# A change to a kernel

A Trainium2 kernel in raw Bass. Each change is traced through the code before it is run; then its result is given, and at the end why.

## The inputs

From the reference program:

~~~python
kernel_name = 'mk_gnn_ffn_d1_gnn_r8_071fa7'
~~~

The reference program's inputs, by name, type and shape:

~~~text
x: float32 [6250, 256]
src: int32 [100000]
dst: int32 [100000]
edge_attr_96: float32 [100000, 96]
L0_gnn_u: float32 [8, 64]
L0_gnn_W1: float32 [608, 1024]
L0_gnn_b1: float32 [1024]
L0_gnn_W2: float32 [1024, 256]
L0_gnn_b2: float32 [256]
L0_ffn_gate_w: float32 [256, 16]
L0_ffn_gate_b: float32 [16]
L0_ffn_w1: float32 [16, 256, 512]
L0_ffn_b1: float32 [16, 512]
L0_ffn_w2: float32 [16, 512, 256]
L0_ffn_b2: float32 [16, 256]
L0_ffn_gamma: float32 [256]
L0_ffn_beta: float32 [256]
~~~

## The kernel

This version passes the check below. Parts that the changes do not touch are left out, as marked.

~~~python
from contextlib import ExitStack
import concourse.bass as bass
from concourse import mybir
ALU = mybir.AluOpType
ACT = mybir.ActivationFunctionType
AX_X = mybir.AxisListType.X
F32 = mybir.dt.float32
I32 = mybir.dt.int32
U32 = mybir.dt.uint32
P = 128
FMAX = 3.4028234663852886e38
EPS = 1e-5
# ... lines 13 to 15 left out
        self.mem, self.at, self.hi = mem, lo, hi
    def take(self, *shape, parts=P, dt=F32):
        n = 1
        for s in shape:
            n *= s
        assert self.at + n <= self.hi, (self.at, n, self.hi)
        ap = self.mem[0:parts, self.at:self.at + n]
        self.at += n + n % 2
        if dt is not F32:
            ap = ap.bitcast(dt)
        if len(shape) > 1:
            names = [f"d{i}" for i in range(len(shape))]
            sizes = {k: v for k, v in zip(names[1:], shape[1:])}
            ap = ap.rearrange(f"p ({' '.join(names)}) -> p {' '.join(names)}", **sizes)
        return ap
class Steps:
    def __init__(self, eng, sem, base=0):
        self.eng, self.sem, self.base, self.n = eng, sem, base, 0
    def mark(self, ins):
        ins.then_inc(self.sem, 1)
        self.n += 1
        return self.n
    def wait(self, n=None):
        self.eng.wait_ge(self.sem, self.base + (self.n if n is None else n))
def in_pairs(eng, n, body, ahead=0, first=0):
    pairs = (n - ahead) // 2
    with eng.Fori(first // 2, pairs) as g:
        body(g * 2, g, 0)
        body(g * 2 + 1, g, 1)
    for i in range(2 * pairs, n):
        body(i, i // 2, i % 2)
def after(i, g, b, n=1):
    return i + n, g + (b + n) // 2, (b + n) % 2
def gnn_moe_kernel(nc, x, dst, edge_attr, u, gW1, gb1, gW2, gb2, gate_w, gate_b,
                   ew1, eb1, ew2, eb2, gamma, beta, out):
    N, D = x.shape
# ... lines 52 to 54 left out
    NX, _, FF = ew1.shape
    NT = 125
    TILES = N // NT
    MACROS = TILES // 2
    M = 2 * NT
    DC, HC, FC = D // P, HID // P, FF // P
# ... lines 61 to 74 left out
    RING = 2 * ST
    LATE = TILES - 4 * ST
    SLOT_TILES = (2 * N - NX) // P + NX
    EW = DC * FF + FC * D
    OB = 5
    EJ = NX * TILES
    KEYS = 8192
    BATCHES = [(0, 1)] + [(m, m + 2) for m in range(1, MACROS - 2, 2)] + [(MACROS - 2, MACROS - 1), (MACROS - 1, MACROS)]
    CB = 4
    DEEP = 4
    HID_U = D + 3 * EF
    LINKS = [(lo, min(lo + 512, SLOTS)) for lo in range(0, SLOTS, 512)]
    assert TILES * NT == N and PIECES * T == E and ROWS * ROWE == E and TILES % ST == 0 and PAD % 2 == 0 and N <= KEYS
# ... lines 88 to 96 stand in the diff
        return t.rearrange("(i p a) d -> i p a d", a=2, p=NT)
    def batch_rows(t, m0, m1):
        return t[m0 * M:m1 * M].rearrange("(i p a) d -> p i a d", a=2, p=NT)
    dst2 = dst.rearrange("(r c) -> r c", c=ROWE)
    dst_rows = dst.rearrange("(q t) -> q t", t=T)
    edges_q = edge_attr.rearrange("(q t) f -> q t f", t=T)
    sum_q = s_sum.rearrange("(q t) f -> q t f", t=T)
    max_q = s_max.rearrange("(q t) f -> q t f", t=T)
    with ExitStack() as ctx:
# ... lines 106 to 115 stand in the diff
        ones = k.take(P)
        zeros = k.take(P)
        numbers = k.take(P)
        b1col = k.take(HC)
        cbias = k.take(HC)
        b2bc = k.take(2, D, parts=NT)
        gammabc = k.take(D, parts=NT)
        betabc = k.take(D, parts=NT)
# ... lines 124 to 126 left out
        epsc = k.take(1)
        node = k.take(TILES, parts=NT)
        below = k.take(TILES, parts=NT)
        heads_seen, rows_seen, rowf, endn, has, cp, rch, tA, tB, tC = (k.take(TILES, parts=NT) for _ in range(10))
        startn = k.take(TILES + 1, parts=NT)
# ... lines 132 to 138 stand in the diff
        Lo = k.take(TILES, NX, parts=NT)
        gatef = k.take(MACROS, parts=1)
# ... lines 141 to 147 stand in the diff
        mean2, dev_2 = (k.take(2, parts=NT) for _ in range(2))
        rstd_2, nmr_2 = (k.take(TILES, parts=NT) for _ in range(2))
        mvc = [k.take(CB, 2, parts=NT) for _ in range(2)]
        statc = [k.take(CB, 6, parts=NT) for _ in range(2)]
        sdc = [k.take(CB, parts=NT) for _ in range(2)]
        rsc = [k.take(CB, parts=NT) for _ in range(2)]
        nmc = [k.take(CB, parts=NT) for _ in range(2)]
        a = Area(mem, KEPT, A1)
        Eb = [a.take(T, EF) for _ in range(2)]
        Sb = a.take(T, EF)
        wexp = mem[:, ROUTE_END:ROUTE_END + NX * EW].rearrange("p (e w) -> p e w", e=NX)
        wexp1 = wexp[:, :, 0:DC * FF].rearrange("p e (c f) -> p e c f", c=DC)
        wexp2 = wexp[:, :, DC * FF:EW].rearrange("p e (c d) -> p e c d", c=FC)
        X2T_AT = ROUTE_END
        EARLY = (A1 - ROUTE_END) // EW
# ... lines 163 to 166 left out
        W2 = a.take(HC, D)
        WORK = a.at
        XR = [a.take(2, D, parts=NT) for _ in range(2)]
        XN = [a.take(2, D, parts=NT) for _ in range(2)]
# ... lines 171 to 183 left out
        X2now = a.take(2, D, parts=NT)
        x2T = a.take(DC, M)
        dropped2 = a.take(D, parts=NT)
# ... lines 187 to 191 left out
        a = Area(mem, WORK + 8 * D, WORK_END)
# ... lines 193 to 203 left out
        a = Area(mem, KEPT, X2T_AT)
# ... lines 205 to 209 left out
        v0 = a.take(2, TILES, parts=NT)
        one_hot = a.at
        OL = [a.take(OB, P, parts=NT) for _ in range(2)]
        OH = [a.take(OB, SLOT_TILES, parts=NT) for _ in range(2)]
        a = Area(mem, one_hot, X2T_AT)
# ... lines 215 to 221 stand in the diff
        YO = [a.take(D) for _ in range(2)]
# ... lines 223 to 230 stand in the diff
        keep = [bank(7, b * 2 * T, (b * 2 + 1) * T) for b in range(2)]
        bound = [bank(7, (b * 2 + 1) * T, (b * 2 + 2) * T) for b in range(2)]
        ld_dst, ld_par, consts, consts_step = sem("ld_dst"), sem("ld_par"), sem("consts_ready"), sem("consts_step")
        mask_step, dve_setup = sem("mask_step"), sem("dve_setup")
        diag_ready, heads_spread, heads_copied, link_step = sem("diag_ready"), sem("heads_spread"), sem("heads_copied"), sem("link_step")
# ... lines 236 to 251 left out
        pick_step = sem("pick_step")
        ix_copied, carried, joined, node_rows = sem("ix_copied"), sem("carried"), sem("joined"), sem("node_rows")
        xr_got = [sem(f"xr_got{i}") for i in range(2)]
        residual_ready, x1_ready = sem("residual_ready"), sem("x1_ready")
        moments2_step, norm2_step, rstd2_ready = sem("moments2_step"), sem("norm2_step"), sem("norm2_rstd_ready")
# ... lines 257 to 266 stand in the diff
        h2_ready, y_psum, y_ready = sem("h2_ready"), sem("y_psum"), sem("y_ready")
# ... lines 268 to 274 stand in the diff
        def hold(eng, sem, value):
            eng.wait_ge(sem, value)
            eng.sem_inc(passed, 1)
        def row(ap, parts):
            return ap.rearrange("(o n) -> o n", o=1).to_broadcast([parts, ap.shape[0]])
# ... lines 280 to 285 left out
        def _(sp):
            sp.dma_start(Dst[:, 1:CHUNKS, :], dst_rows[LASTP:PIECES, :].rearrange("(s p) t -> p s t", p=P)).then_inc(ld_dst, 16)
            sp.dma_start(Dst[PAD:P, 0, :], dst_rows[0:LASTP, :]).then_inc(ld_dst, 16)
            sp.dma_start(Dst[0:PAD, 0, :], dst_rows[0:PAD, :]).then_inc(ld_dst, 16)
            def load_edges(b, lo, first=0):
                for t0, t1 in CUTS:
                    sp.dma_start(Eb[b][first:P, t0:t1, :], edges_q[bass.ds(lo, P - first), t0:t1, :]).then_inc(e_got[b], 16)
            load_edges(0, PIECES - P)
            load_edges(1, PIECES - 2 * P)
            def weight(dst_ap, src):
                sp.dma_start(dst_ap, src).then_inc(ld_w, 16)
            weight(W1x, gW1[0:D, :].rearrange("(c p) h -> p c h", p=P))
            weight(W1a, gW1[D:D + 3 * EF, :].rearrange("(s f) h -> f s h", f=EF))
            weight(W2, gW2.rearrange("(c p) d -> p c d", p=P))
            weight(b2bc, spread(row(gb2, NT), 1, 2))
            weight(betabc, row(beta, NT))
# ... lines 302 to 304 left out
            def edge_chunk(s, g, b):
                sp.wait_ge(sum_scanned, s + 1)
                for t0, t1 in CUTS:
                    sp.dma_start(sum_q[bass.ds(s * P, P), t0:t1, :], Sb[:, t0:t1, :]).then_inc(st_sum, 16)
                sp.wait_ge(max_scanned, s + 1)
                for t0, t1 in CUTS:
                    sp.dma_start(max_q[bass.ds(s * P, P), t0:t1, :], Eb[b][:, t0:t1, :]).then_inc(st_max[b], 16)
                sp.wait_ge(carry_ready, s + 1)
                sp.dma_start(carry[bass.ds(s * P, P)], CR[b].rearrange("p s f -> p (s f)")).then_inc(st_car[b], 16)
                if isinstance(s, int) and s < 2:
                    lo, hi = ((LATE, TILES), (0, LATE))[s]
                    sp.wait_ge(starts_ready, s + 1)
                    sp.dma_start(endn[0:NT - 1, lo:hi], startn[1:NT, lo:hi]).then_inc(ends_got, 16)
                    sp.dma_start(endn[NT - 1:NT, lo:hi], startn[0:1, lo + 1:hi + 1]).then_inc(ends_got, 16)
                sp.wait_ge(st_sum, (s + 2) * 16 * len(CUTS))
                sp.wait_ge(st_max[b], (g + 1) * 16 * len(CUTS))
                sp.wait_ge(st_car[b], (g + 1) * 16)
                sp.sem_inc(chunk_done, 1)
                if isinstance(s, int) and s + 2 == FULL:
                    load_edges(b, 0, PAD)
                elif not isinstance(s, int) or s + 2 < FULL:
# ... lines 326 to 328 left out
            in_pairs(sp, CHUNKS, edge_chunk, ahead=4, first=2)
            def expert_weights(e):
                sp.dma_start(wexp1[:, bass.ds(e, 1)], ew1[bass.ds(e, 1)].rearrange("e (c p) f -> p e c f", p=P)).then_inc(w_loaded, 16)
                sp.dma_start(wexp2[:, bass.ds(e, 1)], ew2[bass.ds(e, 1)].rearrange("e (c p) d -> p e c d", p=P)).then_inc(w_loaded, 16)
            for e in range(EARLY):
                expert_weights(e)
# ... lines 335 to 342 stand in the diff
                m0, m1 = BATCHES[n]
# ... lines 344 to 352 stand in the diff
            sp.wait_ge(yo_stored[1], SLOT_TILES // 2 * 16)
            for n in range(DEEP):
# ... lines 355 to 363 stand in the diff
                sp.dma_start(out[m0 * M:m1 * M].rearrange("(a p) d -> p a d", p=NT), FO[n % 2][:, 0:2 * (m1 - m0)]).then_inc(out_stored[n % 2], 16)
            for b in range(2):
                sp.wait_ge(out_stored[b], (len(BATCHES) + 1 - b) // 2 * 16)
        @block.gpsimd
        def _(pool):
            st = Steps(pool, consts_step)
            st.mark(pool.memset(ident, 0.0))
            st.mark(pool.memset(upper, 1.0))
            st.mark(pool.memset(ones, 1.0))
            st.mark(pool.memset(zeros, 0.0))
            st.mark(pool.memset(epsc, EPS))
            st.mark(pool.memset(rpow, -0.5))
            st.mark(pool.iota(slot_no, pattern=[[P, SLOT_TILES]], base=0, channel_multiplier=1,
                              allow_small_or_imprecise_dtypes=True))
            st.mark(pool.memset(rowbias, 0.5 * ROWS - 1.0))
            st.mark(pool.iota(numbers, pattern=[[1, P]], base=0, channel_multiplier=0,
                              allow_small_or_imprecise_dtypes=True))
            st.mark(pool.iota(node, pattern=[[NT, TILES]], base=0, channel_multiplier=1,
                              allow_small_or_imprecise_dtypes=True))
            st.mark(pool.iota(code, pattern=[[KEYS, 2], [M, MACROS], [1, 2]], base=-2 * KEYS, channel_multiplier=2,
                              allow_small_or_imprecise_dtypes=True))
            st.wait()
# ... lines 386 to 389 left out
            pool.tensor_scalar(below, node, 0.5, None, ALU.subtract).then_inc(below_ready, 1)
            for n in range(GROUPS):
                lo, hi = TILES - (n + 1) * ST, TILES - n * ST
                pool.wait_ge(rows_ready, n + 1)
                for j in range(lo, hi):
# ... lines 395 to 397 left out
                    pool.indirect_dma_start(out=SR[:, slot % RING, :], out_offset=None, in_=dst2,
                                            in_offset=bass.IndirectOffsetOnAxis(rowU[:, j:j + 1], 0)).then_inc(row_got[slot % RING], 16)
            pool.wait_ge(index_ready, 1)
            def gather(i, g, b):
                level = pool.value_load(gatei[0:1, bass.ds(MACROS - 1 - i, 1)], min_val=1, max_val=LEVELS)
                hold(pool, turned, i + 1)
                pool.tensor_copy(IXn[b], IX[:, bass.ds(2 * (MACROS - 1 - i), 2), :]).then_inc(ix_copied, 1)
                pool.wait_ge(ix_copied, i + 1)
                hold(pool, chunk_done, level * LEVEL)
                for lv in range(1, LEVELS + 1):
                    edges, pieces = lv * LEVEL * P * T, lv * LEVEL * P
                    with pool.If(level == lv):
                        for a in range(2):
                            last, before = (bass.IndirectOffsetOnAxis(IXn[b][:, a, n:n + 1], 0) for n in range(2))
                            pool.indirect_dma_start(out=GM[b][:, a, :], out_offset=None, in_=s_max[0:edges], in_offset=last).then_inc(gathered[b], 16)
                            pool.indirect_dma_start(out=GS[b][:, a, :], out_offset=None, in_=s_sum[0:edges], in_offset=last).then_inc(gathered[b], 16)
                            pool.indirect_dma_start(out=GC[b][:, a, :], out_offset=None, in_=carry[0:pieces], in_offset=before).then_inc(gathered[b], 16)
            def cut(i, g, b):
                pool.wait_ge(gathered[b], (g + 1) * 6 * 16)
                pool.wait_ge(joined, i + 1)
                pool.tensor_tensor(diff, GC[b][:, :, EF:2 * EF], GM[b], ALU.subtract).then_inc(diffed, 1)
            def join(i, g, b):
# ... lines 420 to 422 left out
                pool.tensor_tensor(take_p, GM[b], take_p, ALU.mult).then_inc(picked, 1)
                pool.wait_ge(picked, i + 1)
                pool.tensor_tensor(RAW[b][:, :, 1, :], take_c, take_p, ALU.add).then_inc(joined, 1)
            def norm1(i):
# ... lines 427 to 429 left out
                s2.wait()
                s2.mark(pool.tensor_tensor(rstd_1, dev_1, rpow, ALU.pow))
                s2.wait()
                pool.tensor_tensor(nmr_1, mean1, rstd_1, ALU.mult).then_inc(rstd1_ready, 1)
# ... lines 434 to 437 left out
            def norm2(i):
# ... lines 439 to 445 left out
                pool.tensor_tensor(nmr_2[:, at], mean2, rstd_2[:, at], ALU.mult).then_inc(rstd2_ready, 1)
            def residual(i, g, b):
                if not isinstance(i, int) or i:
# ... lines 449 to 454 left out
            def rows_step(i, g, b):
                more = not isinstance(i, int) or i + 1 < MACROS
                norm = not isinstance(i, int) or i >= 1
                if norm:
# ... lines 459 to 464 left out
                if norm:
                    norm2(i - 1)
                if not isinstance(i, int) or i + 2 < MACROS:
                    gather(*after(i, g, b, 2))
            pool.sem_inc(joined, 1)
# ... lines 470 to 474 left out
            rows_step(0, 0, 0)
            rows_step(1, 0, 1)
            pool.wait_ge(index_ready, 2)
            in_pairs(pool, MACROS, rows_step, ahead=3, first=2)
# ... lines 479 to 488 stand in the diff
                                        in_offset=bass.IndirectOffsetOnAxis(slot_now[b], 0)).then_inc(xg_got[b], 16)
# ... lines 490 to 504 stand in the diff
                if n >= 2:
                    pool.wait_ge(f_out, n - 1)
                pool.tensor_tensor(FB[n % 2][:, 0:a], FX1[n % DEEP][:, 0:a], spread(betabc, 1, a), ALU.add).then_inc(f_beta, 1)
            def times_gamma(n):
                a = 2 * (BATCHES[n][1] - BATCHES[n][0])
                pool.wait_ge(f_norm, n + 1)
                pool.tensor_tensor(FN[n % 2][:, 0:a], FN[n % 2][:, 0:a], spread(gammabc, 1, a), ALU.mult).then_inc(f_scaled, 1)
            pool.wait_ge(yo_stored[0], (SLOT_TILES - SLOT_TILES // 2) * 16)
            pool.wait_ge(yo_stored[1], SLOT_TILES // 2 * 16)
            add_beta(0)
            add_beta(1)
            for n in range(len(BATCHES)):
                times_gamma(n)
                if n + 2 < len(BATCHES):
                    add_beta(n + 2)
        @block.scalar
        def _(act):
            def param(dst_ap, src, slow=False):
                act.dma_start(dst_ap, src, allow_slow_non_contiguous=slow).then_inc(ld_par, 16)
# ... lines 524 to 529 left out
            for sm in (x1_st, x2_st):
                act.sem_inc(sm, 16)
# ... lines 532 to 546 left out
            def pick_rows(n):
                lo, hi = TILES - (n + 1) * ST, TILES - n * ST
                act.wait_ge(heads_counted, (n + 1) * ST)
                act.activation(rowf[:, lo:hi], heads_seen[:, lo:hi], ACT.Relu, bias=rowbias, scale=0.5).then_inc(row_step, 1)
                act.wait_ge(row_step, n + 1)
                act.activation(rowU[:, lo:hi], rowf[:, lo:hi], ACT.Identity).then_inc(rows_ready, 1)
# ... lines 553 to 558 left out
            act.activation(HS, ps[0:64, 0:SLOTS], ACT.Identity).then_inc(heads_copied, 1)
            act.wait_ge(u_psum, 1)
            act.activation(u0, bank(4, HC, HC + 1, GF), ACT.Identity).then_inc(u_ready, 1)
# ... lines 562 to 565 left out
            act.activation(cbias, bank(4, 0, HC), ACT.Identity).then_inc(cbias_ready, 1)
            act.wait_ge(eb1_psum, 1)
            act.activation(eb1c.rearrange("p e c -> p (e c)"), bank(3, 0, NX * FC), ACT.Identity).then_inc(eb1_ready, 1)
# ... lines 569 to 574 left out
            def carry_in(i, g, b):
# ... lines 576 to 579 left out
                for a in range(2):
                    act.activation(take_p[:, a, :], diff[:, a, :], ACT.Sign, scale=cp[:, bass.ds(2 * (MACROS - 1 - i) + a, 1)]).then_inc(pick_step, 1)
# ... lines 582 to 584 left out
                act.activation(take_p, take_c, ACT.Identity, bias=ones[0:NT, 0:1], scale=-1.0).then_inc(carried, 1)
            def moments1(i, g, b, part):
                s2 = Steps(act, moments1_step, i * 4)
                if part == 0:
# ... lines 589 to 591 left out
                    for a in range(2):
                        s2.mark(act.activation(dropped2, XR[b][:, a, :], ACT.Identity, scale=-1.0 / D, accum_out=mean1[:, a:a + 1]))
                        s2.wait()
                else:
                    s2.n = 2
                    for a in range(2):
                        s2.mark(act.activation(dropped2, XR[b][:, a, :], ACT.Square, bias=mean1[:, a:a + 1], accum_out=dev_1[:, a:a + 1]))
                        s2.wait()
            def load_x(i, b):
                act.dma_start(XR[b], by_macro(x)[bass.ds(MACROS - 1 - i, 1)]).then_inc(xr_got[b], 16)
            def mask_rows(i, g, b):
                act.wait_ge(joined, i + 2)
                for a in range(2):
                    j = bass.ds(2 * (MACROS - 1 - i) + a, 1)
                    act.activation(NB[b][:, a, 0:2, :], RAW[b][:, a, :, :], ACT.Identity, scale=has[:, j])
                    act.activation(NB[b][:, a, 2, :], RAW[b][:, a, 0, :], ACT.Identity, scale=rch[:, j])
                act.wait_ge(rstd1_ready, i + 1)
                for a in range(2):
                    ins = act.activation(XN[b][:, a, :], XR[b][:, a, :], ACT.Identity, bias=nmr_1[:, a:a + 1], scale=rstd_1[:, a:a + 1])
                ins.then_inc(node_rows, 1)
            def take_turned(i, g, b):
                act.wait_ge(turned, i + 3)
                act.activation(XT[b], bank(0, 0, DC * M).rearrange("p (c n) -> p c n", c=DC), ACT.Identity)
                act.activation(AT[b][:, 0:2, :], bank(1, 0, 2 * M, EF).rearrange("p (s n) -> p s n", s=2), ACT.Identity)
                act.activation(AT[b][:, 2, :], bank(2, 0, M, EF), ACT.Identity).then_inc(turned_out, 1)
            def relu(i, g, hc):
# ... lines 618 to 620 left out
                act.activation(H[:, hc, :], bank(3 + hc % 2, 0, M), ACT.Relu, bias=cbias[:, hc:hc + 1]).then_inc(h_ready, 1)
            def moments2(i, part):
                s2 = Steps(act, moments2_step, i * 4)
                if part == 0:
                    act.wait_ge(x1_ready, i + 1)
                    if not isinstance(i, int) or i:
                        act.wait_ge(rstd2_ready, i)
                    for a in range(2):
                        s2.mark(act.activation(dropped2, GO[:, a, :], ACT.Identity, scale=-1.0 / D, accum_out=mean2[:, a:a + 1]))
                        s2.wait()
                else:
                    s2.n = 2
                    for a in range(2):
                        s2.mark(act.activation(dropped2, GO[:, a, :], ACT.Square, bias=mean2[:, a:a + 1], accum_out=dev_2[:, a:a + 1]))
                        s2.wait()
# ... lines 636 to 641 stand in the diff
                                         scale=rstd_2[:, bass.ds(2 * (MACROS - 1 - i) + a, 1)])
                ins.then_inc(x2_rows, 1)
            def store_x1(i):
                act.wait_ge(x1_ready, i + 1)
# ... lines 646 to 652 stand in the diff
                act.activation(x2T, bank(6, 0, DC * M).rearrange("p (c n) -> p c n", c=DC), ACT.Identity).then_inc(x2_out, 1)
            def take_logits(r):
                act.wait_ge(logits, r + 2)
                act.activation(Lo[:, bass.ds(2 * (MACROS - 1 - r), 2), :], bank(6, 0, 2 * NX, NT).rearrange("p (a e) -> p a e", a=2),
                               ACT.Identity).then_inc(logits_out, 1)
            def take_g(i, g, b):
                act.wait_ge(g_psum, i + 2)
                act.wait_ge(x1_st, (i + 1) * 16)
                for a in range(2):
                    ins = act.activation(GO[:, a, :], bank(5, a * D, (a + 1) * D, NT), ACT.Identity)
                ins.then_inc(g_out, 1)
            def gnn_step(i, g, b):
                more = not isinstance(i, int) or i + 1 < MACROS
                norm = not isinstance(i, int) or i >= 1
                logit = not isinstance(i, int) or i >= 2
                for hc in range(HC):
# ... lines 669 to 674 left out
                    if norm and hc == 4:
                        store_x1(i - 1)
                    if norm and hc in (4, 5):
# ... lines 678 to 681 left out
                    if hc == 4 and (not isinstance(i, int) or i + 2 < MACROS):
# ... lines 683 to 686 left out
                if norm:
# ... lines 688 to 699 left out
            in_pairs(act, MACROS, gnn_step, ahead=3, first=2)
# ... lines 701 to 709 left out
            act.activation(v0[:, 1, :], v0[:, 0, :], ACT.Exp).then_inc(e_gap, 1)
            act.wait_ge(texp_ready, 1)
            def expert_relu(i, g, b):
                e = act.value_load(texp[0:1, bass.ds(i, 1)], min_val=0, max_val=NX - 1)
                act.wait_ge(h1_psum, i + 1)
                act.wait_ge(y_psum, i + 1)
                for c in range(FC):
                    ins = act.activation(hT[b][:, c, :], bank(2 + b, c * P, (c + 1) * P), ACT.Relu,
# ... lines 718 to 732 stand in the diff
                act.activation(sdc[n % 2][:, 0:tiles], mvc[n % 2][:, 0:tiles, 1], ACT.Sqrt, bias=epsc[0:NT]).then_inc(f_sd, 1)
            def last_norm(n):
                m0, m1 = BATCHES[n]
                act.wait_ge(f_stat, n + 1)
# ... lines 737 to 750 stand in the diff
        def _(pe):
            for sm, n in ((turned, 2), (turned_out, 1), (h_ready, 2), (g_psum, 1), (g_out, 1), (logits, 1), (x2_out, 1), (logits_out, 1),
                          (hot_used, 2), (x2_turned, 1), (xt_psum, 2), (xt_ready, 2), (h2_ready, 2), (y_psum, 2), (y_ready, 2)):
                pe.sem_inc(sm, n)
            pe.wait_ge(consts, 1)
# ... lines 756 to 760 left out
            pe.matmul(bank(4, HC, HC + 1, GF), urow, ones[0:1, 0:1], start=True, stop=True).then_inc(u_psum, 1)
            pe.transpose(bank(3, 0, NX * FC), eb1row, ident[0:NX * FC, 0:NX * FC]).then_inc(eb1_psum, 1)
            pe.wait_ge(u_ready, 1)
            pe.matmul(bank(4, 0, HC), b1row, ident[0:HC, 0:HC], start=True, stop=False)
            for hc in range(HC):
                ins = pe.matmul(bank(4, hc, hc + 1), W1u[:, hc * P:(hc + 1) * P], u0, start=False, stop=(hc == HC - 1))
# ... lines 767 to 770 left out
            def turn(i, g, b):
                pe.wait_ge(node_rows, i + 1)
                pe.wait_ge(turned_out, i + 1)
                for a in range(2):
                    for c in range(DC):
                        pe.transpose(bank(0, c * M + a * NT, c * M + (a + 1) * NT), XN[b][:, a, c * P:(c + 1) * P], ident[0:NT, 0:NT])
                    for s in range(3):
                        ins = pe.transpose(bank(1 + s // 2, s % 2 * M + a * NT, s % 2 * M + (a + 1) * NT, EF), NB[b][:, a, s, :], ident[0:NT, 0:NT])
# ... lines 779 to 835 left out
            for kk in range(2):
                def place(n, g, b, kk=kk):
                    pe.wait_ge(oh_ready, n + 1 + kk * (TILES // OB))
# ... lines 839 to 842 left out
            pe.matmul(slots, zeros[0:NT, 0:P], ones[0:NT, 0:SLOT_TILES], start=False, stop=True).then_inc(slots_psum, 1)
            pe.wait_ge(slots_ready, 1)
            pe.wait_ge(texp_ready, 1)
            pe.wait_ge(w_loaded, 2 * NX * 16)
            def turn_slots(i, g, b):
                pe.wait_ge(xg_got[b], (g + 1) * 16)
                pe.wait_ge(xt_ready, i + 1)
                for c in range(DC):
                    ins = pe.transpose(bank(b, c * P, (c + 1) * P), XG[b][:, c * P:(c + 1) * P], ident)
                ins.then_inc(xt_psum, 1)
# ... lines 853 to 855 left out
            def expert1(i, g, b):
                pe.wait_ge(w1_staged, i + 1)
                pe.wait_ge(xt_ready, i + 3)
# ... lines 859 to 863 left out
            def expert2(i, g, b):
                w = weights(i, DC * FF)
                pe.wait_ge(h2_ready, i + 3)
                pe.wait_ge(y_ready, i + 1)
# ... lines 868 to 881 left out
        def _(dve):
            dve.sem_inc(st_sum, 16 * len(CUTS))
            st = Steps(dve, dve_setup)
            def op(ins, then=None):
                st.mark(ins)
                st.wait()
# ... lines 888 to 890 left out
            dve.tensor_tensor(diag.rearrange("p (c n) -> p c n", n=P), spread(ident, 1, CHUNKS), spread(headf, 2, P), ALU.mult).then_inc(diag_ready, 1)
# ... lines 892 to 899 left out
            st.wait()
            op(dve.memset(CT[1][0:32], 0.0))
            op(dve.memset(CT[1][32:64], -FMAX))
            def edges(s, g, b):
# ... lines 904 to 908 left out
                m1 = Steps(dve, mask_step, s * 3)
                m1.mark(dve.tensor_tensor(keep[b][:, 0:T - 1], Dst[:, now, 0:T - 1].rearrange("p o t -> p (o t)"),
                                          Dst[:, now, 1:T].rearrange("p o t -> p (o t)"), ALU.is_equal))
                m1.wait()
                m1.mark(dve.tensor_scalar(bound[b], keep[b], 2.0, -1.0, ALU.mult, ALU.add))
                m1.wait()
                m1.mark(dve.tensor_scalar(bound[b], bound[b], FMAX, None, ALU.mult))
                m1.wait()
# ... lines 917 to 933 left out
                s1.wait()
# ... lines 935 to 938 left out
                s1.wait()
# ... lines 940 to 943 left out
                s1.wait()
                assert s1.n == 22
                dve.sem_inc(carry_ready, 1)
# ... lines 947 to 951 left out
            def index(lo, hi, part):
# ... lines 953 to 956 left out
                dve.sem_inc(starts_ready, 1)
# ... lines 958 to 974 left out
                op(dve.reciprocal(tB[:, c], tA[:, c]))
                op(dve.tensor_tensor(rch[:, c], tB[:, c], has[:, c], ALU.mult))
                dve.sem_inc(index_ready, 1)
            dve.wait_ge(row_counted, TILES - LATE)
            op(dve.memset(startn[:, TILES:TILES + 1], float(E)))
# ... lines 980 to 983 left out
            in_pairs(dve, CHUNKS, edges, first=2)
# ... lines 985 to 989 left out
            for e in range(NX):
                st.mark(dve.memset(ioe[:, :, e:e + 1], float(NX - e)))
            st.mark(dve.memset(keepm, 1.0))
            st.wait()
# ... lines 994 to 996 left out
            def top(O, at):
                op(dve.tensor_reduce(at, Lo, AX_X, ALU.max))
                op(dve.tensor_tensor(Rk, Lo, each_expert(at), ALU.is_equal))
                op(dve.tensor_tensor(Rk, Rk, ioe, ALU.mult))
                op(dve.tensor_reduce(tA, Rk, AX_X, ALU.max))
                op(dve.tensor_tensor(O, Rk, each_expert(tA), ALU.is_equal))
            top(Oa, v0[:, 0, :])
            op(dve.scalar_tensor_tensor(out=Lo.rearrange("p j e -> p (j e)"), in0=Oa.rearrange("p j e -> p (j e)"), scalar=-3.0e38,
                                        in1=Lo.rearrange("p j e -> p (j e)"), op0=ALU.mult, op1=ALU.add))
# ... lines 1006 to 1011 stand in the diff
            op(dve.tensor_tensor_scan(out=incl.rearrange("p e j -> p (e j)"), data0=keepm.rearrange("p e j -> p (e j)"),
                                      data1=tot.rearrange("p e j -> p (e j)"), initial=0.0, op0=ALU.mult, op1=ALU.add))
            op(dve.tensor_scalar(eN, incl[:, :, TILES - 1], 1.0 / P, 0.5 - 0.5 / P, ALU.mult, ALU.add))
            op(dve.tensor_scalar(eN, eN, ROUND, None, ALU.add))
            op(dve.tensor_scalar(eN, eN, ROUND, None, ALU.subtract))
            op(dve.tensor_tensor_scan(out=eI, data0=ones[0:NT, 0:NX], data1=eN, initial=0.0, op0=ALU.mult, op1=ALU.add))
            op(dve.tensor_tensor(eE, eI, eN, ALU.subtract))
            op(dve.tensor_scalar(eE, eE, float(P), None, ALU.mult))
            op(dve.tensor_tensor(tcmp, spread(eI[0:1], 1, SLOT_TILES), spread(numbers[0:1, 0:SLOT_TILES], 2, NX), ALU.is_le))
            op(dve.tensor_reduce(tsum, tcmp, AX_X, ALU.add))
            op(dve.tensor_scalar(tsum, tsum, float(NX - 1), None, ALU.min))
            dve.tensor_copy(texp, tsum).then_inc(texp_ready, 1)
            op(dve.tensor_tensor(incl, incl, tot, ALU.subtract))
            for n in range(2):
                op(dve.tensor_tensor(incl[:, n * NX // 2:(n + 1) * NX // 2, :], incl[:, n * NX // 2:(n + 1) * NX // 2, :],
                                     bank(4 + n, 0, EJ // 2, NT).rearrange("p (e j) -> p e j", j=TILES), ALU.add))
            op(dve.tensor_tensor(incl, incl, spread(eE, 2, TILES), ALU.add))
            for kk, O in enumerate((Oa, Ob)):
                op(dve.tensor_tensor(Rk, O, incl.rearrange("p e j -> p j e"), ALU.mult))
                op(dve.tensor_reduce(loq[:, kk, :], Rk, AX_X, ALU.add))
            flat2 = "p k j -> p (k j)"
            op(dve.tensor_scalar(hiq, loq, 1.0 / P, -0.5 + 0.5 / P, ALU.mult, ALU.add))
            op(dve.tensor_scalar(hiq, hiq, ROUND, None, ALU.add))
            op(dve.tensor_scalar(hiq, hiq, ROUND, None, ALU.subtract))
            op(dve.scalar_tensor_tensor(out=loq.rearrange(flat2), in0=hiq.rearrange(flat2), scalar=-float(P), in1=loq.rearrange(flat2), op0=ALU.mult, op1=ALU.add))
            for kk in range(2):
                def hi_rows(n, g, b, kk=kk):
                    dve.wait_ge(hot_used, n + 1 + kk * (TILES // OB))
                    dve.tensor_tensor(OL[b], spread(numbers[0:NT], 1, OB), spread(loq[:, kk, bass.ds(n * OB, OB)], 2, P), ALU.is_equal)
                    for m in range(OB):
                        j = bass.ds(n * OB + m, 1)
                        ins = dve.scalar_tensor_tensor(out=OH[b][:, m, :], in0=numbers[0:NT, 0:SLOT_TILES], scalar=hiq[:, kk, j],
                                                       in1=code[:, kk, j].to_broadcast([NT, SLOT_TILES]), op0=ALU.is_equal, op1=ALU.mult)
                    ins.then_inc(oh_ready, 1)
                in_pairs(dve, TILES // OB, hi_rows)
# ... lines 1047 to 1062 stand in the diff
                e = dve.value_load(texp[0:1, bass.ds(i, 1)], min_val=0, max_val=NX - 1)
                if not isinstance(i, int) or i >= 2:
                    dve.wait_ge(h1_psum, i - 1)
                dve.tensor_copy(w1now[b].rearrange("p c f -> p (c f)"), wexp[:, bass.ds(e, 1), 0:DC * FF].rearrange("p o w -> p (o w)")).then_inc(w1_staged, 1)
            def take_y(i, g, b):
                e = dve.value_load(texp[0:1, bass.ds(i, 1)], min_val=0, max_val=NX - 1)
# ... lines 1069 to 1080 stand in the diff
            stage_w1(1, 0, 1)
            take_slots(0, 0, 0)
            take_slots(1, 0, 1)
# ... lines 1084 to 1108 stand in the diff
                f1.wait()
                dve.sem_inc(f_var, 1)
            def scale_shift(n):
                b, tiles = n % 2, 2 * (BATCHES[n][1] - BATCHES[n][0])
                dve.wait_ge(f_sd, n + 1)
                f1.mark(dve.reciprocal(rsc[b][:, 0:tiles], sdc[b][:, 0:tiles]))
                f1.wait()
                dve.scalar_tensor_tensor(out=nmc[b][:, 0:tiles], in0=mvc[b][:, 0:tiles, 0], scalar=-1.0, in1=rsc[b][:, 0:tiles],
                                         op0=ALU.mult, op1=ALU.mult).then_inc(f_stat, 1)
            def finish(n):
                tiles = 2 * (BATCHES[n][1] - BATCHES[n][0])
                dve.wait_ge(f_scaled, n + 1)
                dve.wait_ge(f_beta, n + 1)
                if n >= 2:
# ... lines 1123 to 1137 stand in the diff
        'L0_ffn_gate_b', 'L0_ffn_w1', 'L0_ffn_b1', 'L0_ffn_w2', 'L0_ffn_b2', 'L0_ffn_gamma', 'L0_ffn_beta']
_OUTS = [((6250, 256), 'float32')]
def kernel(**inputs):
    import numpy as _np
    import concourse.bacc as _bacc
# ... lines 1143 to 1146 left out
    for name in _INS:
        a = _np.ascontiguousarray(inputs[name])
        arrays[f"in_{name}_dram"] = a
        args.append(nc.dram_tensor(f"in_{name}_dram", a.shape, _mybir.dt.from_np(a.dtype), kind="ExternalInput").ap())
    for i, (shape, dtype) in enumerate(_OUTS):
        dt = _mybir.dt.from_np(_np.dtype(dtype))
        args.append(nc.dram_tensor(f"out_{i}_dram", shape, dt, kind="ExternalOutput").ap())
# ... lines 1154 to 1157 left out
~~~

## The check

Each version is built for the chip and then run in the instruction-level simulator with its race detector on. The run must end, and the outputs must be finite and agree with the reference within bounds. A version can fail by a data race, a semaphore race, a deadlock, NaN or inf, wrong values, a read of memory that it has not written, or a refusal by the build. The simulator fills memory that was never written with NaN and refuses most reads of bytes that still belong to an earlier tile. The race detector takes semaphore waits and drains, with what follows from them, as order. Queue order serves between TensorE's matmuls and transposes, except in the row-tile case below; on another engine it does not order a compute instruction's write after an earlier compute instruction's read, whatever the distance. It also counts as data races, when nothing orders them, two engines on one PSUM bank and 32-partition quadrant, reads included; two matmuls from different row tiles of one tiling mode into one bank and quadrant; and two Pool instructions in which different Q7 cores both read or both write the same 16 partitions, the cores being counted from each operand's start partition. A wait on an engine's compute instruction covers its earlier compute instructions. Most reads of SBUF or PSUM bytes last written under another tensor's name are refused, padding included.

## Change 1, to the kernel above

~~~diff
--- before.py
+++ after.py
@@ -88,9 +88,9 @@
     s_sum = nc.dram_tensor("run_sum", [SLOTS * T, EF], F32).ap()
     s_max = nc.dram_tensor("run_max", [SLOTS * T, EF], F32).ap()
     carry = nc.dram_tensor("piece_carry", [SLOTS, 2 * EF], F32).ap()
-    x2_d = nc.dram_tensor("x2_normed", [N, D], F32).ap()
+    x2_d = nc.dram_tensor("x2_and_weights", [N, D + 2], F32).ap()
     x1_d = nc.dram_tensor("x1_rows", [N, D], F32).ap()
-    ya_d = nc.dram_tensor("expert_rows", [2 * KEYS + SLOT_TILES * P, D], F32).ap()
+    ya_d = nc.dram_tensor("x2_plus_experts", [KEYS + SLOT_TILES * P, D], F32).ap()
     def by_macro(t):
         return t.rearrange("(i a p) d -> i p a d", a=2, p=NT)
     def by_pair(t):
@@ -106,10 +106,10 @@
         def sem(name):
             return ctx.enter_context(nc.semaphore(name))
         TOTAL = 53200
-        KEPT = 5700
+        KEPT = 5820
         mem = ctx.enter_context(nc.sbuf_tensor("mem", [P, TOTAL], F32))
         A1 = KEPT + 3 * T * EF
-        ROUTE_END = 18700
+        ROUTE_END = 18800
         k = Area(mem, 0, KEPT)
         ident = k.take(P)
         upper = k.take(NT, parts=NT)
@@ -132,7 +132,7 @@
         rowbias = k.take(1, parts=NT)
         rpow = k.take(2, parts=NT)
         slot_no = k.take(SLOT_TILES)
-        wsel = k.take(2, TILES, parts=NT)
+        wsel = k.take(TILES, 2, parts=NT)
         IX = k.take(TILES, 2, parts=NT, dt=U32)
         rowU = k.take(TILES, parts=NT, dt=U32)
         mean1, dev_1, rstd_1, nmr_1 = (k.take(2, parts=NT) for _ in range(4))
@@ -141,7 +141,7 @@
         gatei = k.take(MACROS, parts=1, dt=I32)
         code = k.take(2, TILES, parts=NT)
         fromU, intoU = (k.take(SLOT_TILES, dt=U32) for _ in range(2))
-        slotf, second = (k.take(SLOT_TILES) for _ in range(2))
+        slotf, second, slotw = (k.take(SLOT_TILES) for _ in range(3))
         slot_now = [k.take(1, dt=U32) for _ in range(2)]
         into_now = [k.take(1, dt=U32) for _ in range(2)]
         texp = k.take(SLOT_TILES, parts=1, dt=I32)
@@ -215,7 +215,7 @@
         tcmp = a.take(SLOT_TILES, NX, parts=1)
         tsum = a.take(SLOT_TILES, parts=1)
         a = Area(mem, KEPT, ROUTE_END)
-        XG = [a.take(D) for _ in range(2)]
+        XG = [a.take(D + 2) for _ in range(2)]
         XgT = [a.take(DC, P) for _ in range(2)]
         w1now = [a.take(DC, FF) for _ in range(2)]
         hT = [a.take(FC, P) for _ in range(2)]
@@ -223,8 +223,8 @@
         eb2bc = a.take(NX, D)
         FX1 = [a.take(CB, D, parts=NT) for _ in range(DEEP)]
         a = Area(mem, ROUTE_END, TOTAL)
-        FY = [[a.take(CB, D, parts=NT) for _ in range(2)] for _ in range(DEEP)]
-        FX2, FT, FS, FN, FB, FO = ([a.take(CB, D, parts=NT) for _ in range(2)] for _ in range(6))
+        FY = [a.take(CB, D, parts=NT) for _ in range(DEEP)]
+        FN, FB, FO = ([a.take(CB, D, parts=NT) for _ in range(2)] for _ in range(3))
         ps = ctx.enter_context(nc.psum_tensor("ps", [P, 8 * 512], F32))
         def bank(n, lo=0, hi=512, parts=P):
             return ps[0:parts, n * 512 + lo:n * 512 + hi]
@@ -257,10 +257,12 @@
         turned, turned_out = sem("turned"), sem("turned_out")
         h_psum, h_ready, g_psum, g_out = sem("h_psum"), sem("h_ready"), sem("g_psum"), sem("g_out")
         x1_st, x2_st = sem("x1_rows_stored"), sem("x2_rows_stored")
+        y_begun, weights_ready, weights_stored = sem("sums_begun"), sem("weights_ready"), sem("weights_stored")
         x2_rows, x2_stored, x2_turned, x2_out, logits, logits_out, eb2_loaded = sem("x2_rows"), sem("x2_stored"), sem("x2_turned"), sem("x2_turned_out"), sem("logits"), sem("logits_out"), sem("eb2_loaded")
         route, prefix_in, prefix_out, gap_ready, e_gap, slots_in = sem("route_step"), sem("prefix_in"), sem("prefix_out"), sem("gap_ready"), sem("e_gap"), sem("hi_lo_ready")
         ol_ready, oh_ready, hot_used = sem("lo_hot_ready"), sem("hi_hot_ready"), sem("one_hots_used")
         slots_psum, slots_ready, texp_ready, w_loaded = sem("slots_psum"), sem("slots_ready"), sem("tile_experts_ready"), sem("expert_weights_loaded")
+        slot_weighed, y_added = sem("slot_weighed"), sem("y_added")
         slot_copied, into_copied = sem("slot_copied"), sem("into_copied")
         xg_got = [sem(f"slot_rows_got{i}") for i in range(2)]
         xt_psum, xt_ready, h1_psum, w1_staged = sem("xt_psum"), sem("xt_ready"), sem("h1_psum"), sem("w1_staged")
@@ -268,7 +270,7 @@
         yo_stored = [sem(f"expert_rows_stored{i}") for i in range(2)]
         fx_got = [sem(f"final_x1_got{i}") for i in range(DEEP)]
         fy_got = [sem(f"final_y_got{i}") for i in range(DEEP)]
-        f_x2, f_step, f_read, f_var, f_sd, f_stat, f_norm, f_scaled, f_beta, f_out = (sem(f"final_{n}") for n in ("x2", "step", "y_read", "var", "sd", "stat", "norm", "scaled", "beta", "out"))
+        f_step, f_var, f_sd, f_stat, f_norm, f_scaled, f_beta, f_out = (sem(f"final_{n}") for n in ("step", "var", "sd", "stat", "norm", "scaled", "beta", "out"))
         out_stored = [sem(f"out_stored{i}") for i in range(2)]
         dve_free = sem("dve_done_with_route")
         passed = sem("waits_passed")
@@ -335,8 +337,12 @@
             sp.wait_ge(logits, MACROS + 1)
             sp.wait_ge(x2_st, (MACROS + 1) * 16)
             sp.wait_ge(x1_st, (MACROS + 1) * 16)
+            sp.wait_ge(y_begun, MACROS * 16)
             with sp.Fori(EARLY, NX) as e:
                 expert_weights(e)
+            sp.wait_ge(weights_ready, 1)
+            for a in range(2):
+                sp.dma_start(batch_rows(x2_d, 0, MACROS)[:, :, a, D:D + 2], wsel[:, a::2, :], allow_slow_non_contiguous=True).then_inc(weights_stored, 16)
             sp.wait_ge(dve_free, 1)
             sp.dma_start(eb2bc, eb2.rearrange("(o e) d -> o e d", o=1).to_broadcast([P, NX, D])).then_inc(eb2_loaded, 16)
             def load_x1(n):
@@ -344,9 +350,7 @@
                 sp.dma_start(FX1[n % DEEP][:, 0:2 * (m1 - m0)].rearrange("p (i a) d -> p i a d", a=2), batch_rows(x1_d, m0, m1)).then_inc(fx_got[n % DEEP], 16)
             def load_y(n):
                 m0, m1 = BATCHES[n]
-                for kk in range(2):
-                    sp.dma_start(FY[n % DEEP][kk][:, 0:2 * (m1 - m0)].rearrange("p (i a) d -> p i a d", a=2),
-                                 batch_rows(ya_d[kk * KEYS:kk * KEYS + N], m0, m1)).then_inc(fy_got[n % DEEP], 16)
+                sp.dma_start(FY[n % DEEP][:, 0:2 * (m1 - m0)].rearrange("p (i a) d -> p i a d", a=2), batch_rows(ya_d[0:N], m0, m1)).then_inc(fy_got[n % DEEP], 16)
             for n in range(DEEP):
                 load_x1(n)
             sp.wait_ge(yo_stored[0], (SLOT_TILES - SLOT_TILES // 2) * 16)
@@ -355,9 +359,8 @@
                 load_y(n)
             for n, (m0, m1) in enumerate(BATCHES):
                 if n + DEEP < len(BATCHES):
-                    sp.wait_ge(f_read, n + 1)
+                    sp.wait_ge(f_norm, n + 1)
                     load_y(n + DEEP)
-                    sp.wait_ge(f_x2, n + 1)
                     sp.wait_ge(f_beta, n + 1)
                     load_x1(n + DEEP)
                 sp.wait_ge(f_out, n + 1)
@@ -479,10 +482,12 @@
             add_rows(MACROS - 1)
             norm2(MACROS - 1)
             pool.wait_ge(x2_st, (MACROS + 1) * 16)
+            pool.wait_ge(y_begun, MACROS * 16)
+            pool.wait_ge(weights_stored, 32)
             pool.wait_ge(slots_ready, 1)
             pool.wait_ge(dve_free, 1)
             def slot_rows(i, g, b):
-                hold(pool, xt_psum, i + 1)
+                hold(pool, xt_ready, i + 1)
                 pool.tensor_copy(slot_now[b], fromU[:, bass.ds(i, 1)]).then_inc(slot_copied, 1)
                 hold(pool, slot_copied, i + 1)
                 pool.indirect_dma_start(out=XG[b], out_offset=None, in_=x2_d,
@@ -490,15 +495,22 @@
             def expert_rows(i, g, b):
                 hold(pool, y_ready, i + 3)
                 pool.tensor_copy(into_now[b], intoU[:, bass.ds(i, 1)]).then_inc(into_copied, 1)
+                if not isinstance(i, int) or i >= 2:
+                    hold(pool, yo_stored[1 - b], (g + b) * 16)
+                elif i == 1:
+                    hold(pool, yo_stored[0], 16)
                 hold(pool, into_copied, i + 1)
-                pool.indirect_dma_start(out=ya_d, out_offset=bass.IndirectOffsetOnAxis(into_now[b], 0), in_=YO[b], in_offset=None).then_inc(yo_stored[b], 16)
+                pool.indirect_dma_start(out=ya_d, out_offset=bass.IndirectOffsetOnAxis(into_now[b], 0), in_=YO[b], in_offset=None,
+                                        compute_op=ALU.add).then_inc(yo_stored[b], 16)
             def slots_step(i, g, b):
                 if not isinstance(i, int) or i + 4 < SLOT_TILES:
                     slot_rows(*after(i, g, b, 4))
                 expert_rows(i, g, b)
             for i in range(4):
                 slot_rows(i, i // 2, i % 2)
-            in_pairs(pool, SLOT_TILES, slots_step, ahead=4)
+            slots_step(0, 0, 0)
+            slots_step(1, 0, 1)
+            in_pairs(pool, SLOT_TILES, slots_step, ahead=4, first=2)
             def add_beta(n):
                 a = 2 * (BATCHES[n][1] - BATCHES[n][0])
                 pool.wait_ge(fx_got[n % DEEP], (n // DEEP + 1) * 16)
@@ -636,6 +648,8 @@
             def write_x2(i):
                 act.wait_ge(rstd2_ready, i + 1)
                 act.wait_ge(x2_turned, i + 1)
+                if not isinstance(i, int) or i:
+                    act.wait_ge(y_begun, i * 16)
                 hold(act, x2_st, (i + 1) * 16)
                 for a in range(2):
                     ins = act.activation(X2now[:, a, :], GO[:, a, :], ACT.Identity, bias=nmr_2[:, bass.ds(2 * (MACROS - 1 - i) + a, 1)],
@@ -646,7 +660,8 @@
                 act.dma_start(by_pair(x1_d)[bass.ds(MACROS - 1 - i, 1)], GO).then_inc(x1_st, 16)
             def store_x2(i):
                 act.wait_ge(x2_rows, i + 1)
-                act.dma_start(by_pair(x2_d)[bass.ds(MACROS - 1 - i, 1)], X2now).then_inc(x2_st, 16)
+                act.dma_start(by_pair(x2_d)[bass.ds(MACROS - 1 - i, 1), :, :, 0:D], X2now).then_inc(x2_st, 16)
+                act.dma_start(by_pair(ya_d[0:N])[bass.ds(MACROS - 1 - i, 1)], X2now).then_inc(y_begun, 16)
             def take_x2(r):
                 act.wait_ge(x2_turned, r + 2)
                 act.wait_ge(logits, r + 1)
@@ -718,15 +733,6 @@
                                          bias=eb1c[:, bass.ds(e, 1), c])
                 ins.then_inc(h2_ready, 1)
             in_pairs(act, SLOT_TILES, expert_relu)
-            def normed_again(n):
-                m0, m1 = BATCHES[n]
-                act.wait_ge(fx_got[n % DEEP], (n // DEEP + 1) * 16)
-                if n >= 2:
-                    act.wait_ge(f_read, n - 1)
-                for a in range(2 * (m1 - m0)):
-                    j = 2 * m0 + a
-                    ins = act.activation(FX2[n % 2][:, a, :], FX1[n % DEEP][:, a, :], ACT.Identity, bias=nmr_2[:, j:j + 1], scale=rstd_2[:, j:j + 1])
-                ins.then_inc(f_x2, 1)
             def deviation(n):
                 tiles = 2 * (BATCHES[n][1] - BATCHES[n][0])
                 act.wait_ge(f_var, n + 1)
@@ -737,14 +743,11 @@
                 if n >= 2:
                     act.wait_ge(f_out, n - 1)
                 for a in range(2 * (m1 - m0)):
-                    ins = act.activation(FN[n % 2][:, a, :], FS[n % 2][:, a, :], ACT.Identity, bias=nmc[n % 2][:, a:a + 1], scale=rsc[n % 2][:, a:a + 1])
+                    ins = act.activation(FN[n % 2][:, a, :], FY[n % DEEP][:, a, :], ACT.Identity, bias=nmc[n % 2][:, a:a + 1], scale=rsc[n % 2][:, a:a + 1])
                 ins.then_inc(f_norm, 1)
             act.wait_ge(yo_stored[0], (SLOT_TILES - SLOT_TILES // 2) * 16)
             act.wait_ge(yo_stored[1], SLOT_TILES // 2 * 16)
-            normed_again(0)
             for n in range(len(BATCHES)):
-                if n + 1 < len(BATCHES):
-                    normed_again(n + 1)
                 deviation(n)
                 last_norm(n)
         @block.tensor
@@ -1006,6 +1009,11 @@
             top(Ob, v0[:, 1, :])
             dve.tensor_tensor(both.rearrange("p e j -> p j e"), Oa, Ob, ALU.add).then_inc(prefix_in, 1)
             dve.tensor_tensor(v0[:, 0, :], v0[:, 1, :], v0[:, 0, :], ALU.subtract).then_inc(gap_ready, 1)
+            dve.wait_ge(e_gap, 1)
+            op(dve.tensor_scalar(tB, v0[:, 1, :], 1.0, None, ALU.add))
+            op(dve.reciprocal(wsel[:, :, 0], tB))
+            op(dve.tensor_tensor(wsel[:, :, 1], wsel[:, :, 0], v0[:, 1, :], ALU.mult))
+            dve.tensor_tensor(wsel[:, :, 1], wsel[:, :, 1], wsel[:, :, 0], ALU.subtract).then_inc(weights_ready, 1)
             dve.wait_ge(prefix_out, 1)
             op(dve.tensor_copy(tot.rearrange("p e j -> p (e j)")[:, 0:EJ // 2], bank(6, 0, EJ // 2, NT)))
             op(dve.tensor_copy(tot.rearrange("p e j -> p (e j)")[:, EJ // 2:EJ], bank(7, 0, EJ // 2, NT)))
@@ -1047,16 +1055,15 @@
             dve.wait_ge(slots_psum, 1)
             op(dve.tensor_scalar(slotf, bank(0, 0, SLOT_TILES), float(2 * KEYS), None, ALU.add))
             op(dve.tensor_scalar(second, slotf, float(KEYS), None, ALU.is_ge))
-            op(dve.scalar_tensor_tensor(out=second, in0=second, scalar=-float(KEYS), in1=slotf, op0=ALU.mult, op1=ALU.add))
-            op(dve.tensor_scalar(fromU, second, float(N - 1), None, ALU.min))
-            op(dve.scalar_tensor_tensor(out=second, in0=slotf, scalar=float(2 * KEYS), in1=slot_no, op0=ALU.is_ge, op1=ALU.mult))
-            dve.tensor_tensor(intoU, slotf, second, ALU.add).then_inc(slots_ready, 1)
-            dve.wait_ge(e_gap, 1)
-            op(dve.tensor_scalar(tB, v0[:, 1, :], 1.0, None, ALU.add))
-            op(dve.reciprocal(wsel[:, 0, :], tB))
-            op(dve.tensor_tensor(wsel[:, 1, :], wsel[:, 0, :], v0[:, 1, :], ALU.mult))
+            op(dve.scalar_tensor_tensor(out=slotf, in0=second, scalar=-float(KEYS), in1=slotf, op0=ALU.mult, op1=ALU.add))
+            op(dve.tensor_scalar(fromU, slotf, float(N - 1), None, ALU.min))
+            op(dve.scalar_tensor_tensor(out=slotw, in0=slotf, scalar=float(KEYS), in1=slot_no, op0=ALU.is_ge, op1=ALU.mult))
+            dve.tensor_tensor(intoU, slotf, slotw, ALU.add).then_inc(slots_ready, 1)
             dve.sem_inc(dve_free, 1)
             def take_slots(i, g, b):
+                dve.wait_ge(xg_got[b], (g + 1) * 16)
+                dve.scalar_tensor_tensor(out=slotw[:, bass.ds(i, 1)], in0=XG[b][:, D + 1:D + 2], scalar=second[:, bass.ds(i, 1)], in1=XG[b][:, D:D + 1],
+                                         op0=ALU.mult, op1=ALU.add).then_inc(slot_weighed, 1)
                 dve.wait_ge(xt_psum, i + 3)
                 dve.tensor_copy(XgT[b].rearrange("p c n -> p (c n)"), bank(b, 0, DC * P)).then_inc(xt_ready, 1)
             def stage_w1(i, g, b):
@@ -1069,12 +1076,16 @@
                 dve.wait_ge(y_psum, i + 3)
                 if not isinstance(i, int) or i >= 2:
                     dve.wait_ge(yo_stored[b], g * 16)
-                dve.tensor_tensor(YO[b], bank(6 + b, 0, D), eb2bc[:, bass.ds(e, 1), :].rearrange("p o d -> p (o d)"), ALU.add).then_inc(y_ready, 1)
+                dve.tensor_tensor(YO[b], bank(6 + b, 0, D), eb2bc[:, bass.ds(e, 1), :].rearrange("p o d -> p (o d)"), ALU.add).then_inc(y_added, 1)
+                dve.wait_ge(slot_weighed, i + 3)
+                hold(dve, y_added, i + 1)
+                dve.tensor_scalar(YO[b], YO[b], slotw[:, bass.ds(i, 1)], None, ALU.mult).then_inc(y_ready, 1)
             def expert_step(i, g, b):
                 if not isinstance(i, int) or i + 2 < SLOT_TILES:
                     stage_w1(*after(i, g, b, 2))
                     take_slots(*after(i, g, b, 2))
                 take_y(i, g, b)
+            dve.sem_inc(slot_weighed, 2)
             dve.wait_ge(eb2_loaded, 16)
             dve.wait_ge(w_loaded, 2 * NX * 16)
             stage_w1(0, 0, 0)
@@ -1084,25 +1095,11 @@
             expert_step(0, 0, 0)
             expert_step(1, 0, 1)
             in_pairs(dve, SLOT_TILES, expert_step, ahead=2, first=2)
-            def add_expert(n, kk):
-                m0, m1 = BATCHES[n]
-                b = n % 2
-                if kk == 0:
-                    dve.wait_ge(f_x2, n + 1)
-                    dve.wait_ge(fy_got[n % DEEP], (n // DEEP + 1) * 32)
-                elif n >= 2:
-                    dve.wait_ge(f_norm, n - 1)
-                before, after_ = ((FX2[b], FT[b]), (FT[b], FS[b]))[kk]
-                for a in range(2 * (m1 - m0)):
-                    f1.mark(dve.scalar_tensor_tensor(out=after_[:, a, :], in0=FY[n % DEEP][kk][:, a, :], scalar=wsel[:, kk, 2 * m0 + a:2 * m0 + a + 1],
-                                                     in1=before[:, a, :], op0=ALU.mult, op1=ALU.add))
-                f1.wait()
-                if kk == 1:
-                    dve.sem_inc(f_read, 1)
             def moments(n):
                 b, tiles = n % 2, 2 * (BATCHES[n][1] - BATCHES[n][0])
+                dve.wait_ge(fy_got[n % DEEP], (n // DEEP + 1) * 16)
                 for a in range(tiles):
-                    f1.mark(dve.bn_stats(statc[b][:, a, :], FS[b][:, a, :]))
+                    f1.mark(dve.bn_stats(statc[b][:, a, :], FY[n % DEEP][:, a, :]))
                 f1.wait()
                 for a in range(tiles):
                     f1.mark(dve.bn_aggr(mvc[b][:, a, :], statc[b][:, a, :]))
@@ -1123,15 +1120,10 @@
                     dve.wait_ge(out_stored[n % 2], n // 2 * 16)
                 dve.tensor_tensor(FO[n % 2][:, 0:tiles], FN[n % 2][:, 0:tiles], FB[n % 2][:, 0:tiles], ALU.add).then_inc(f_out, 1)
             f1 = Steps(dve, f_step)
-            add_expert(0, 0)
-            add_expert(0, 1)
             moments(0)
             for n in range(len(BATCHES)):
-                if n + 1 < len(BATCHES):
-                    add_expert(n + 1, 0)
                 scale_shift(n)
                 if n + 1 < len(BATCHES):
-                    add_expert(n + 1, 1)
                     moments(n + 1)
                 finish(n)
 _INS = ['x', 'dst', 'edge_attr_96', 'L0_gnn_u', 'L0_gnn_W1', 'L0_gnn_b1', 'L0_gnn_W2', 'L0_gnn_b2', 'L0_ffn_gate_w',
~~~

### Trace

1. The hunks, in order.
- `x2_d` becomes [N, D+2] and `ya_d` becomes [KEYS + SLOT_TILES*P, D].
- KEPT grows by 120 and ROUTE_END by 100; `wsel` changes layout; `slotw` is new; XG rows are D+2 wide; FY is single; FX2, FT and FS go.
- Semaphores `y_begun`, `weights_ready`, `weights_stored`, `slot_weighed` and `y_added` arrive; `f_x2` and `f_read` go.
- SP stores the weights into `x2_d`; `load_y` is one DMA and its reuse waits `f_norm`.
- Pool: `slot_rows` holds on `xt_ready`; `expert_rows` accumulates, chained on `yo_stored`; the first two steps are peeled.
- ACT: `write_x2` waits `y_begun`; `store_x2` also starts `ya_d`; `normed_again` goes; `last_norm` reads FY.
- DVE: the weights move earlier; slot decoding changes; `take_slots` computes `slotw`; `take_y` scales YO; `add_expert` goes; `moments` reads FY.

2. Space. SLOT_TILES depends on NX, which is 16 by the printed shape of `L0_ffn_w1`, so it is 113. The kept area gains one `slotw`, and KEPT gains 120. The XG area gains 4 words and loses 20. The XG area takes 12804 of its 12980 words; for the kept area, with lines left out, no total can be formed.

3. Seeding. `store_x2(i)` issues two DMAs from X2now, on `x2_st` and `y_begun`. Is X2now overwritten too early? `write_x2(i)` waits `y_begun` at `i * 16`, so seeds 0..i-1 have landed. Expert weights later loaded over that region wait `y_begun` at `MACROS * 16` on SP. Pool waits the same before its first accumulate. N = MACROS*M, so every row 0..N-1 of `ya_d` is seeded. This closes.

4. Weights. DVE waits `e_gap`, then forms w0 = 1/(1+e) and w1 = w0*e, and stores w1-w0 in `wsel[:, :, 1]`. Each `op` waits, and the last instruction raises `weights_ready`. SP's two stores cover a = 0, 1, each [125, MACROS, 2] on both sides, with row i*250 + 2p + a. `code` has the pattern M*i + a + 2p, which matches. Pool waits `weights_stored` 32 and `x2_st` before gathering, so XG columns D and D+1 are written. Could the earlier `e_gap` wait form a cycle? ACT's Exp needs `gap_ready`, raised on the line above. The ACT lines just before Exp are left out, but no printed line makes Exp wait on later DVE work.

5. Slot decoding. For first choices, 2*KEYS plus the code gives the row; for second choices row+8192; an empty slot gives 16384. `second` is 0, 1, 1. The new `slotf` is row, row, 8192. `fromU` is the row or N-1. `slotw` is 0, 0, slot_no. So `intoU` is the row for real slots and 8192+slot_no for empty ones. The maximum is 8192 + SLOT_TILES*128 - 1, inside `ya_d`.

6. `slotw` reuse: the `intoU` instruction reads `slotw`, and `take_slots(0)` later writes its column 0. DVE queue order would not suffice. `dve.wait_ge(xg_got[b], ...)` waits a gather that Pool issued after `slots_ready`, which that very instruction raises. Ordered. `take_y(i)` waits `slot_weighed` i+3, with 2 given beforehand: `take_slots(i)` brings it to exactly i+3.

7. XG reuse: `slot_rows(i)` waits `xt_ready` i+1. PE gives 2 at the start, so copies 0..i-2 are done. The copy of i-2 waited `xt_psum` i+1 (transpose i-2 done), and the weighing stands before it on DVE. Both XG readers are covered. For cycles: `slot_rows(4)` needs `take_slots(2)`, which is in `expert_step(0)` before `take_y(0)` and needs gather 2, issued before the loop. `slot_rows(2)` needs `take_slots(0)`, issued before `expert_step(0)`. In a middle trip, i=50, `slot_rows(54)` needs `take_slots(52)` from `expert_step(50)`, which precedes `take_y(50)`, the source of `expert_rows(50)`. No cycle is visible.

8. Accumulate order. The Trainium skill's DMA page says that an accumulate beside another write of the same bytes can lose one, and that the earlier semaphore must be awaited. Step i=1 holds `yo_stored[0]` 16. Step i=2 (g=1, b=0) holds `yo_stored[1]` 16. Step i=3 (g=1, b=1) holds `yo_stored[0]` 32. Step 50 (g=25, b=0) holds `yo_stored[1]` at 400, which is odd steps 1..49. Each waits its predecessor, so all are chained, the last included. The same page wants unique indices within a DMA: a tile serves one expert, a token meets an expert once, and empty slots have distinct slot numbers. That closes. Accumulate from Pool is the legal route.

9. `take_y` scaling: the add raises `y_added`, `hold` waits i+1, and the in-place scale raises `y_ready`. The scale reads only SBUF. YO reuse waits `yo_stored[b]` g*16. Closed.

10. What does the accumulate read? `compute_op=ALU.add` with `out=ya_d` reads each destination row first, as the DMA page says: "The accumulate reads its destination and writes it later". Rows 0..6249 hold the seeds. Rows 8192+slot_no are written by no earlier instruction: `store_x2` covers only `ya_d[0:N]`, and no memset or other DMA writes the tensor before the accumulates. Do empty slots exist? SLOT_TILES*128 is at least (2N-NX-127) + 128*NX, which exceeds 2N by 127*NX - 127, so for more than one expert there are always empty slots. Before the change those rows received plain writes; now they are read while never written. The simulator fills such bytes with NaN, so NaN plus a finite YO row is stored back.

11. Does that NaN reach the output? `load_y` reads only `ya_d[0:N]`, and no index below N comes from an empty slot. So the output stays finite; only the read itself offends. Whether the simulator tests the destination operand of an accumulating DMA decides this; the stated check fails a version for reading memory that it has not written.

12. Final phase. `moments(n)` waits `fy_got` (n//4+1)*16, one DMA per fill. `last_norm(n)` reads FY after `f_stat`, so after those loads. `load_y(n+4)` waits `f_norm` n+1, after both readers. FX1 is now read only by `add_beta`, under `f_beta`. `mvc[b]` is rewritten in `moments(n)`; its reader `scale_shift(n-2)` is covered because `finish(n-2)` waits `f_scaled`, behind `f_norm` and `f_stat`. `sdc` reuse is covered by `last_norm(n-2)` waiting `f_stat`. The sum x2 + w0*y0 + w1*y1 agrees with the old FS.

13. Weighing. Orders, counts and values close. The remaining fault is the accumulate onto the never-written spill rows of `ya_d`, met at the first expert tile with an empty slot and present on every schedule. The forecast is a refused read of unwritten memory, with a pass possible if the accumulate's destination is not tested, since nothing downstream reads those rows.

Verdict before the run: it reads memory that it has not written, or goes out of bounds (chance of passing: 40 in 100).

### Result

The version passed the check.

## Why change 1 passed

A near version failed with a data race:

~~~text
RaceCondition: Single-core race (core 0)
WRITE(mem) without proper synchronization with prior op READ(mem) which is PE instruction #1971, but this WRITE is only synchronized with PE instructions through #1970. The current op is SDMA packets on SWDGE queue 0 (qPoolDynamic) engines 0,1,2,3,4,5,6,7,8,9,10,11,12,13,14,15 (#202 on engine 0).
Prior Instruction I-5084 :  PE Matmult wait:S[xt_ready]>=1 out=[dt.float32@ps_set:[[4096, 128], [1, 128]]] in=[dt.float32@mem_set:[[53200, 128], [1, 128]], dt.float32@mem_set+5820:[[53200, 128], [1, 128]]] start_tensor_calc=True stop_tensor_calc=True is_transpose=True tile_size=(128, 128) tile_position=(0, 0) 
[cut]
~~~

From that version to this one:

~~~diff
--- before.py
+++ after.py
@@ -488,5 +488,5 @@
             pool.wait_ge(dve_free, 1)
             def slot_rows(i, g, b):
-                hold(pool, slot_weighed, i + 1)
+                hold(pool, xt_ready, i + 1)
                 pool.tensor_copy(slot_now[b], fromU[:, bass.ds(i, 1)]).then_inc(slot_copied, 1)
                 hold(pool, slot_copied, i + 1)
~~~

The place where the near version broke is the reuse of `XG[b]`. The gather in `slot_rows(i)` overwrites a buffer with two earlier readers: the PE transposes of `turn_slots` and the new DVE weighing in `take_slots`.

`hold(pool, xt_ready, i + 1)` covers both. PE gives `xt_ready` 2 at the start, so `slot_rows(2)`, at value 3, waits for the copy of slot 0. That copy waited `xt_psum` 3, raised by the last transpose of slot 0. It also follows the weighing on DVE, and the check counts a wait on a compute instruction as covering that engine's earlier compute instructions.

The near version held on `slot_weighed`. The weighing stands before `dve.wait_ge(xt_psum, i + 3)` and proves only the DVE read. Its message fits: a SWDGE write to `mem` against a PE transpose reading `mem_set+5820`, where 5820 is KEPT, the start of `XG[0]`. The write was ordered only through #1970, not #1971. The transpose's `xt_ready]>=1` points to slot 0, so the writer is likely the gather of `slot_rows(2)`; the message names no gather index.

The deciding rule is the check's: a write must be ordered after every earlier reader. It comes from the check's statement and the message.

The trace in hindsight. Step 10 set the forecast. From `compute_op=ALU.add` it drew a read of never-written `ya_d` rows, those from 8192 up, which nothing seeds, and step 13 forecast that the simulator refuses it. The reading of the code stands: `store_x2` seeds only `ya_d[0:N]`, and empty slots go to 8192+slot_no. The run was not refused, so the inference from those rows to a failure was wrong; the run does not show how the simulator handles that destination.

Step 11 had the printed evidence for the output: `load_y` reads `batch_rows(ya_d[0:N], m0, m1)`, so the spill rows never reach a result. It named the untested assumption, yet step 13 ranked it above the closed orders.

Step 7 reached the decisive protection and was right: the copy "waited `xt_psum` i+1 (transpose i-2 done), and the weighing stands before it". The counts recomputed in step 8 also hold. The passing version still accumulates onto unseeded rows; no later DMA shown loads them, and no run on the chip is shown.

To carry over. When a change adds a second engine's read of a recycled buffer, check that the refill waits on an event that follows both readers; a semaphore raised by the new reader alone does not cover the old one unless the new reader stands behind a wait that covers it.
